# A change to a kernel

A Trainium2 kernel in raw Bass. Each change is traced through the code before it is run; then its result is given, and at the end why.

## The inputs

From the reference program:

~~~python
kernel_name = 'mk_decoder_preln_d4_seqx_r8_e8f1c8'
~~~

The reference program's inputs, by name, type and shape:

~~~text
x: float32 [4, 512, 128]
ctx_1024: float32 [4, 32, 128]
L0_attn_W_kv: float32 [128, 32]
L0_attn_g_kv: float32 [32]
L0_attn_W_kdec: float32 [32, 128]
L0_attn_W_vdec: float32 [32, 128]
L0_attn_W_q: float32 [128, 64]
L0_attn_W_qdec: float32 [64, 128]
L0_attn_W_krope: float32 [128, 512]
L0_attn_W_qrope: float32 [64, 512]
L0_attn_W_o: float32 [128, 128]
L0_xattn_Wq: float32 [128, 128]
L0_xattn_bq: float32 [128]
L0_xattn_Wk: float32 [128, 128]
L0_xattn_bk: float32 [128]
L0_xattn_Wv: float32 [128, 128]
L0_xattn_bv: float32 [128]
L0_xattn_Wo: float32 [128, 128]
L0_xattn_bo: float32 [128]
L0_ffn_rms_weight: float32 [128]
L0_ffn_gate_w: float32 [8, 128]
L0_ffn_w1: float32 [8, 448, 128]
L0_ffn_w2: float32 [8, 128, 448]
L0_ffn_w3: float32 [8, 448, 128]
L1_attn_Wq: float32 [128, 128]
L1_attn_Wk: float32 [128, 128]
L1_attn_Wv: float32 [128, 128]
L1_attn_Wo: float32 [128, 128]
L1_xattn_Wq: float32 [128, 128]
L1_xattn_bq: float32 [128]
L1_xattn_Wk: float32 [128, 128]
L1_xattn_bk: float32 [128]
L1_xattn_Wv: float32 [128, 128]
L1_xattn_bv: float32 [128]
L1_xattn_Wo: float32 [128, 128]
L1_xattn_bo: float32 [128]
L1_ffn_gate_w: float32 [128, 64]
L1_ffn_shared_gate_w: float32 [128, 1]
L1_ffn_shared_gate_up_w: float32 [128, 512]
L1_ffn_shared_down_w: float32 [256, 128]
L1_ffn_expert_gate_up_w: float32 [64, 128, 128]
L1_ffn_expert_down_w: float32 [64, 64, 128]
L2_attn_w_q: float32 [128, 128]
L2_attn_w_k: float32 [128, 128]
L2_attn_w_v: float32 [128, 128]
L2_attn_w_o: float32 [128, 128]
L2_attn_rel_emb: float32 [65, 8]
L2_ffn_gate_w: float32 [128, 8]
L2_ffn_gate_b: float32 [8]
L2_ffn_w1: float32 [8, 128, 512]
L2_ffn_b1: float32 [8, 512]
L2_ffn_w2: float32 [8, 512, 128]
L2_ffn_b2: float32 [8, 128]
L2_ffn_ws1: float32 [128, 512]
L2_ffn_bs1: float32 [512]
L2_ffn_ws2: float32 [512, 128]
L2_ffn_bs2: float32 [128]
L3_attn_wq: float32 [128, 64]
L3_attn_wk: float32 [128, 64]
L3_attn_wv: float32 [128, 64]
L3_attn_fcq_w: float32 [64, 1024]
L3_attn_fcq_b: float32 [1024]
L3_attn_fck_w: float32 [64, 1024]
L3_attn_fck_b: float32 [1024]
L3_attn_fcv_w: float32 [64, 1024]
L3_attn_fcv_b: float32 [1024]
L3_attn_fco_w: float32 [1024, 128]
L3_attn_fco_b: float32 [128]
L3_xattn_Wq: float32 [128, 128]
L3_xattn_bq: float32 [128]
L3_xattn_Wk: float32 [128, 128]
L3_xattn_bk: float32 [128]
L3_xattn_Wv: float32 [128, 128]
L3_xattn_bv: float32 [128]
L3_xattn_Wo: float32 [128, 128]
L3_xattn_bo: float32 [128]
L3_ffn_router_w: float32 [16, 128]
L3_ffn_bias: float32 [16]
L3_ffn_gate_w: float32 [16, 128, 128]
L3_ffn_up_w: float32 [16, 128, 128]
L3_ffn_down_w: float32 [16, 128, 128]
L3_ffn_sh_gate_w: float32 [128, 256]
L3_ffn_sh_up_w: float32 [128, 256]
L3_ffn_sh_down_w: float32 [256, 128]
~~~

## The kernel

This version passes the check below. Parts that the changes do not touch are left out, as marked.

~~~python
import numpy as np
import concourse.bass as bass
from concourse import mybir
from contextlib import ExitStack
F32 = mybir.dt.float32
BF16 = mybir.dt.bfloat16
F32R = mybir.dt.float32r
ALU = mybir.AluOpType
ACT = mybir.ActivationFunctionType
AX = mybir.AxisListType
B, S, D, H, M = 4, 512, 128, 16, 32
T = B * S
NC = 4
NEG = -1.0e30
class Pack:
    def __init__(self):
        self.at, self.n = {}, 0
# ... lines 18 to 121 left out
def pack_inputs(a):
    L, C = layouts()
    tabs = rope_tables()
    def fill(p, vals):
# ... lines 126 to 156 left out
    E = a["L2_attn_rel_emb"]
# ... lines 158 to 166 left out
    b1 = np.concatenate([a["L2_ffn_b1"].reshape(32, 128), a["L2_ffn_bs1"].reshape(4, 128)], 0).T
# ... lines 168 to 200 left out
    up = np.concatenate([a["L2_ffn_w1"].transpose(1, 0, 2).reshape(128, 32, 128), a["L2_ffn_ws1"].reshape(128, 4, 128)], 1)
# ... lines 202 to 217 left out
    def __init__(self, sem, step=1):
        self.sem, self.step, self.n, self.at = sem, step, 0, {}
    def up(self, key):
        self.n += self.step
        assert self.at.get(key, self.n) == self.n, key
        self.at[key] = self.n
        return self.sem, self.step
# ... lines 225 to 236 left out
    def then_inc(self, sem, n):
        return self
class Eng:
    def __init__(self, e):
        self.e, self.seen = e, {}
    def wait_ge(self, sem, v):
        if self.e is not None and self.seen.get(sem.name, 0) < v:
            self.e.wait_ge(sem, v)
            self.seen[sem.name] = v
    def matmul(self, o, l, r, start=True, stop=True):
        return self.e.matmul(o, l, r, start=start, stop=stop) if self.e else Unwritten()
    def transpose(self, o, i, identity):
        n = i.shape[0]
        return self.e.transpose(o, i, identity[0:n, 0:n]) if self.e else Unwritten()
    def activation(self, o, i, f, bias=0.0, scale=1.0, accum=None):
        if not self.e:
            return Unwritten()
        if accum is None:
            return self.e.activation(o, i, f, bias=bias, scale=scale)
        return self.e.activation(o, i, f, bias=bias, scale=scale, accum_out=accum)
    def tt(self, o, a, b, op):
        return self.e.tensor_tensor(o, a, b, op) if self.e else Unwritten()
# ... lines 259 to 266 left out
    def copy(self, o, i):
        return self.e.tensor_copy(o, i) if self.e else Unwritten()
# ... lines 269 to 297 left out
    def __init__(self, items):
        self.items, self.taken, self.of, self.before = items, [], {}, {}
    def take(self, key):
        n = len(self.taken)
        self.of[key] = self.items[n % len(self.items)]
        self.before[key] = self.taken[n - len(self.items)] if n >= len(self.items) else None
        self.taken.append(key)
        return self.of[key]
# ... lines 306 to 308 left out
    def __init__(self, items):
        super().__init__(items)
        self.last, self.out, self.turn, self.at = [None] * len(items), [False] * len(items), 0, {}
    def take(self, key):
        while self.out[self.turn % len(self.items)]:
            self.turn += 1
            assert self.turn < 100000, key
        i = self.at[key] = self.turn % len(self.items)
        self.turn += 1
        self.of[key], self.before[key], self.last[i], self.out[i] = self.items[i], self.last[i], key, True
        return self.of[key]
# ... lines 320 to 323 left out
        for what, i in order:
# ... lines 325 to 330 left out
def R(ap):
    return ap.bitcast(F32R)
def ch(c):
    return slice(c * 512, (c + 1) * 512)
def tile(c):
    return slice(c * 128, (c + 1) * 128)
class Stage:
    def __init__(self, tag):
        self.tag = tag
# ... lines 340 to 349 left out
class Kit:
    def __init__(self, nc, ins, ctx):
        self.nc, self.ins, self.ctx = nc, ins, ctx
# ... lines 353 to 356 left out
        self.lnT = self.sb("lnT_sb", T)
# ... lines 358 to 369 left out
        self.banks = ctx.enter_context(nc.psum_tensor("ps", [128, 8 * 512], F32))
        self.ps = [self.banks[:, ch(i)] for i in range(8)]
        self.areas = 0
        self.summed = self.event("summed")
        self.exped = self.event("exped")
        self.made_a = self.event("made_a")
        self.maxed = self.event("maxed")
        self.made_v = self.event("made_v")
        self.made_g = self.event("made_g")
# ... lines 379 to 388 left out
    def cst(self, name):
        at, r, c = self.C.at[name]
        return self.wc[0:r, at:at + c]
# ... lines 392 to 394 left out
class Area:
    def __init__(self, k, *more, parts=0):
        n, k.areas = k.areas, k.areas + 1
        self.parts, self.np, self.nr = None, 0, parts
        if parts:
            with k.nc.sbuf_tensor(f"parts{n}", [128, parts], F32) as p:
                with k.nc.sbuf_tensor(f"work{n}", [128, WK - parts], F32) as w:
                    pass
            self.parts = p
        else:
            with k.nc.sbuf_tensor(f"work{n}", [128, WK], F32) as w:
                pass
        self.seg = [[w, 0, WK - parts]] + [list(x) for x in more]
    def part(self, cols):
        self.np += cols
        assert self.np <= self.nr, self.np
        return self.parts[:, self.np - cols:self.np]
    def skip(self, n):
        self.seg[0][1] = n
    def get(self, cols, rows=128):
        for x in self.seg:
            if x[1] + cols <= x[2]:
                x[1] += cols
                return x[0][0:rows, x[1] - cols:x[1]]
        raise ValueError(("no room", cols, self.seg))
    def ring(self, n, cols, rows=128):
        return Slots([self.get(cols, rows) for _ in range(n)])
    def parting(self, n, cols):
        return Slots([self.part(cols) for _ in range(n)])
class Norm(Stage):
    def __init__(self, k, tag):
        super().__init__(tag)
        self.k = k
        A = Area(k)
        self.buffers(A.get(T), A.get(16))
    def buffers(self, sq, r):
        ps = self.k.ps
        self.sq, self.r = sq, r
        self.spread, self.sums = Slots([ps[4], ps[5]]), Slots([ps[6], ps[7]])
# ... lines 434 to 461 left out
            ins = e.matmul(self.spread[c][:, tile(i)], view(self.r[:, 4 * c + i:4 * c + i + 1], [0, 128]), k.cst("id"))
# ... lines 463 to 501 left out
    def __init__(self, k, tag, hT, sq, r):
        Stage.__init__(self, tag)
        self.k, self.hT = k, hT
        self.buffers(sq, r)
# ... lines 506 to 537 left out
        A = Area(k)
# ... lines 539 to 541 left out
        ps = k.ps
        self.Sb, self.Tb, self.Ob, self.Mb = Slots([ps[0], ps[1]]), Slots([ps[2], ps[3]]), Slots([ps[4], ps[5]]), Slots([ps[6], ps[7]])
# ... lines 544 to 546 left out
        self.order = [("query", 0)]
# ... lines 548 to 589 left out
        for what, i in self.order:
# ... lines 591 to 603 left out
                    ins = e.transpose(self.Tb[i][:, tile(c)], self.P[i][:, tile(c)], k.cst("id"))
# ... lines 605 to 624 left out
        for what, i in self.order:
# ... lines 626 to 651 left out
        for what, i in self.order:
# ... lines 653 to 677 left out
        for what, i in self.order:
# ... lines 679 to 684 left out
    def __init__(self, k, tag):
        super().__init__(tag)
        self.k = k
        A = Area(k)
        self.Q, self.kT, self.Kb, self.Vb = A.get(4 * 544), A.get(128), A.get(2048), A.get(2048)
        self.cr, self.P = A.get(2048), [A.get(520) for _ in range(2)]
        self.cv, self.wk, self.e_, self.sl = A.get(520), A.get(520), A.get(512), A.get(512)
        self.wx, self.WS, self.s = A.get(544), A.get(4 * 537), A.get(32)
        self.O = [A.get(512) for _ in range(2)]
        self.Mb = [k.ps[6], k.ps[7]]
        self.Pb, self.Eb = [k.ps[1], k.ps[2], k.ps[3]], [k.ps[4], k.ps[5]]
        self.shifts = k.event("shifts", 16)
    def pe(self, e):
        k, t = self.k, self.tag
        Mb = self.Mb
# ... lines 700 to 812 left out
    def __init__(self, k, tag):
        super().__init__(tag)
        self.k = k
        A = Area(k)
        self.a = [A.get(512, rows=32) for _ in range(2)]
# ... lines 818 to 837 left out
    def __init__(self, k, tag, tabs):
        super().__init__(k, tag)
        self.tabs = tabs
        a = Area(k)
        a.skip(WK - 2048 * len(tabs))
        self.raw = [a.get(2048) for _ in tabs]
        self.picks = k.event("picks_" + tag, 16)
# ... lines 845 to 852 left out
class Attention(Stage):
    def __init__(self, k, tag, l, nJ, nR, by_query, causal, lag):
        super().__init__(tag)
        self.k, self.l, self.nJ, self.nR, self.by_query, self.causal, self.lag = k, l, nJ, nR, by_query, causal, lag
        self.order = []
        self.obias, self.rel = None, None
    def buffers(self, A):
        ps = self.k.ps
        self.Sb, self.Tb, self.Ob, self.Mb = Slots(ps[0:3]), Slots(ps[3:5]), Slots(ps[5:6]), Banks(ps[6:8])
# ... lines 862 to 864 left out
    shared = {"wide": "scaled", "output": "added"}
    def units(self, bt):
# ... lines 867 to 871 left out
    def plan(self):
        order, nJ, nR = self.order, self.nJ, self.nR
        LAG, PVLAG = self.lag
        batches = [(b, r, cb) for b in range(B) for r in range(nR) for cb in range(4)]
        bg, pend, pvq, n = [], [], [], [0]
# ... lines 877 to 928 left out
    def ahead(self, batches):
# ... lines 930 to 952 left out
    def pe(self, e):
        k, t, W = self.k, self.tag, 128 // self.nJ
        self.begin_pe(e)
        for what, i in self.order:
# ... lines 957 to 968 left out
                    ins = e.transpose(self.Tb[i][:, tile(kt)], self.P[i][:, tile(kt)], k.cst("id"))
# ... lines 970 to 992 left out
                    ins = e.matmul(X[:, tile(c)], self.wide[:, tile(c)], k.cst("id"))
# ... lines 994 to 1009 left out
        for what, i in self.order:
# ... lines 1011 to 1039 left out
        ins = e.activation(o, i, ACT.Copy) if made is k.made_a else e.copy(o, i)
        ins.then_inc(*made.up((t, "turned", u)))
    def dve(self, e):
        k, t, nJ = self.k, self.tag, self.nJ
        self.begin_dve(e)
        turns, W = 0, 128 // self.nJ
        before = None
        for what, i in self.order:
# ... lines 1048 to 1085 left out
        for what, i in self.order:
# ... lines 1087 to 1091 left out
class Attention2(Attention):
    def __init__(self, k):
        super().__init__(k, "attn2", 2, 4, 4, True, True, (4, 1))
        self.shared = self.shared | {"turn": "turn read", "sine": "sine read", "value": "value", "stack": "stack read", "near": "near",
                                     "weights": "weights", "near values": "near values", "near output": "near output"}
        A = Area(k, (k.fw, 0, k.FN), (k.wr[1], 2560, k.WR[1]), parts=11264)
        self.K, self.Q = A.parting(2, 2048), A.parting(1, 2048)
        self.nat = A.part(2048)
        self.Qz, self.HL = A.parting(4, 512), A.parting(2, 512)
        self.tmp, self.qf, self.kf = A.get(512), A.get(512), A.get(512)
        self.rel = Near(self, A)
        self.V = A.ring(2, 544)
        self.picks = PickNorm(k, "norm_attn2", [("nat", self.nat)])
        self.buffers(A)
        self.plan()
# ... lines 1107 to 1147 left out
    def ahead(self, batches):
# ... lines 1149 to 1174 left out
        if what in ("turn", "sine", "value", "stack", "near", "weights", "near values", "near output"):
            self.free(e, name)
            X = self.Mb[name]
        if what in ("turn", "sine"):
# ... lines 1179 to 1190 left out
        elif what in ("near", "weights", "near values", "near output"):
# ... lines 1192 to 1212 left out
        ins = e.activation(o, X, ACT.Copy) if made is k.made_a else e.copy(o, X)
# ... lines 1214 to 1249 left out
        elif what in ("near", "weights", "near output"):
            self.rel.dve(e, what, i)
    def prepare_pool(self, e, what, i):
        k, t = self.k, self.tag
        if what == "halves":
            b, a = i
            o, hi, lo = self.qf if a == "q" else self.kf, self.HL[b, a, "hi"], self.HL[b, a, "lo"]
# ... lines 1257 to 1278 left out
        for what, i in self.order:
# ... lines 1280 to 1285 left out
class Near:
    def __init__(self, a, A):
        k = a.k
        self.k, self.t = k, a.tag
        self.sk = [k.dram(f"sk{i}", [128, 1024]) for i in range(2)]
        self.spd = [k.dram(f"sp{i}", [128, 1024]) for i in range(2)]
        self.skw, self.skr = [k.event(f"skw{i}", 16) for i in range(2)], [k.event(f"skr{i}", 16) for i in range(2)]
        self.spw, self.spr = [k.event(f"spw{i}", 16) for i in range(2)], [k.event(f"spr{i}", 16) for i in range(2)]
        self.cleared = k.event("cleared", 16)
        self.BT = [A.get(2560) for _ in range(2)]
        self.PW = k.wr[1][:, 0:2560]
        self.R, self.PS = A.get(512), A.ring(2, 512)
        self.eq, self.ev, self.XT, self.rT = A.get(512), A.get(512), A.get(512), A.get(128)
# ... lines 1299 to 1304 left out
        for what in ("weights", "near values", "near output"):
# ... lines 1306 to 1312 left out
    def span(self, qt):
        lo = 32 if qt == 0 else 0
        return lo, 128 * qt - 32 + lo, 160 - lo
    def last(self, br):
# ... lines 1317 to 1361 left out
                ins = e.transpose(X[:, tile(c)], self.PS[i][:, tile(c)], k.cst("id"))
# ... lines 1363 to 1395 left out
        before = (b, qt - 2) if qt > 1 else (b - 1, qt + 2)
# ... lines 1397 to 1408 left out
    def least_dve(self, e, u, qt, h, X):
        k, t = self.k, self.t
        a = k.stages["attn2"]
        lo, c, n = self.span(qt)
# ... lines 1413 to 1419 left out
    def pool(self, e, bt):
# ... lines 1421 to 1424 left out
        lo, c, n = self.span(qt)
# ... lines 1426 to 1441 left out
        before = (b, qt - 2) if qt > 1 else (b - 1, qt + 2)
# ... lines 1443 to 1455 left out
class Turned(Stage):
    def __init__(self, k, tag, l, nG, nP, causal):
        super().__init__(tag)
        self.k, self.l, self.nG, self.nP, self.causal = k, l, nG, nP, causal
        self.order = []
        self.kts = (3, 2, 1, 0) if causal else (0, 1, 2, 3)
        self.obias = None
        self.pitch = 128 // (2 * nP)
        self.single = False
        self.rest = 1
        self.fill = (0, 1)
    def buffers(self, A, nO=6, nW=6):
# ... lines 1468 to 1470 left out
        self.Ob, self.Mb = Slots([k.ps[6]]), Banks([k.ps[7]])
# ... lines 1472 to 1474 left out
    shared = {"turned": "inverse", "wide": "scaled", "output": "added"}
    def plan(self, ahead, lag=3):
        nP, order = self.nP, self.order
        groups = [(b, g) for b in range(B) for g in range(self.nG)]
        steps = 4 * nP
        units = [bg + (t, p) for bg in groups for t in range(4) for p in range(nP)]
# ... lines 1481 to 1488 left out
        while n < len(units) + steps + lag or self.running or pv:
# ... lines 1490 to 1497 left out
            if pv and pv[0][0] <= n:
                v, last = pv.pop(0)[1:]
# ... lines 1500 to 1538 left out
    def use(self, what, i, read=None):
# ... lines 1540 to 1585 left out
    def last(self, bg):
# ... lines 1587 to 1590 left out
    def first(self, t):
# ... lines 1592 to 1596 left out
    def pe(self, e):
        k, t, W, nH = self.k, self.tag, self.pitch, 2 * self.nP
        for what, i in self.order:
# ... lines 1600 to 1627 left out
                    ins = e.transpose(X[:, tile(c)], self.wide[:, tile(c)], k.cst("id"))
# ... lines 1629 to 1639 left out
    def both_pe(self, e, u, v):
# ... lines 1641 to 1657 left out
        for n in range(max(len(terms) for _, terms, _, _, _ in work)):
            for X, terms, mask, key, old in work:
                if n < len(terms):
                    if n == 0 and old is not None:
                        e.wait_ge(*k.exped[old])
                    last = n == len(terms) - 1 and not self.causal
# ... lines 1664 to 1679 left out
            ins = e.transpose(X[:, tile(c)], self.O[i][:, tile(c)], self.k.cst("id"))
# ... lines 1681 to 1691 left out
            ins = e.transpose(X[:, tile(c)], self.M[i][:, tile(c)], k.cst("id"))
# ... lines 1693 to 1696 left out
        for what, i in self.order:
# ... lines 1698 to 1729 left out
    def dve(self, e):
        k, t, at = self.k, self.tag, self.at
        self.clear_dve(e)
        before = None
        for what, i in self.order:
            if what == "both":
# ... lines 1736 to 1739 left out
                M = self.M[b, g]
# ... lines 1741 to 1747 left out
            elif what == "low maxima":
                M, n = self.M[i], 8 * self.nP
                hi, lo = view(M[:, at:], [self.pitch, n]), view(M[:, at + 1:], [self.pitch, n])
# ... lines 1751 to 1786 left out
        for what, i in self.order:
# ... lines 1788 to 1795 left out
class Eights(Turned):
    shared = Turned.shared | {"maxima": "maxima"}
    at = 24
    def stacks(self, A, nK, nQ=2):
# ... lines 1800 to 1835 left out
    def stack_pe(self, e, i, parts):
# ... lines 1837 to 1840 left out
        for n, a in enumerate("qk"):
            hi, lo = parts[a]
# ... lines 1843 to 1866 left out
class Attention1(Eights):
    shared = Eights.shared | {"value": "value"}
    def __init__(self, k):
        super().__init__(k, "attn1", 1, 4, 2, False)
        A = Area(k, (k.fw, 0, k.FN), parts=10768)
        self.stacks(A, 4, 3)
        self.single, self.rest = True, 2
        self.HL = A.parting(8, 512)
        self.nat = A.part(2048)
        self.tmp, self.f = A.ring(2, 512), A.ring(2, 512)
        self.picks = PickNorm(k, "norm_attn1", [("nat", self.nat)])
        self.buffers(A)
        self.plan(1, 5)
# ... lines 1880 to 1943 left out
    def prepare_pool(self, e, what, i):
        k, t = self.k, self.tag
        if what == "rope":
            b, a = i
            o, hi, lo = self.f[i], self.HL[b, a, "hi"], self.HL[b, a, "lo"]
# ... lines 1949 to 1955 left out
class Attention0(Eights):
    shared = Eights.shared | {"kv": "kv", "norm": "norm", "query": "query", "content": "content", "value": "value"}
    def __init__(self, k):
        super().__init__(k, "attn0", 0, 4, 2, True)
        A = Area(k, (k.fw, 0, k.FN), parts=15888)
        self.stacks(A, 3)
        self.HL = A.parting(12, 512)
        self.nat = A.part(2048)
        self.CL = A.parting(8, 512)
        self.picks = PickNorm(k, "norm_attn0", [("nat", self.nat)])
        self.buffers(A)
        self.single, self.fill = True, (5, 4)
        self.kvn, self.qc = A.get(512, rows=32), A.get(512)
        self.f, self.tmp, self.cf = A.ring(2, 512), A.ring(2, 512), A.ring(2, 512)
        self.s, self.v = A.get(512, rows=32), A.get(512, rows=32)
        self.plan(1)
# ... lines 1972 to 2041 left out
        if what in ("kv", "norm", "query", "content", "value"):
# ... lines 2043 to 2084 left out
        if what in ("kv", "norm", "query", "content"):
# ... lines 2086 to 2121 left out
    def prepare_pool(self, e, what, i):
        k, t = self.k, self.tag
        if what == "content":
            b, a = i
            hi, lo = self.CL[b, a, "hi"], self.CL[b, a, "lo"]
# ... lines 2127 to 2131 left out
        elif what == "rope":
            b, g, a = i
            o, hi, lo = self.f[i], self.HL[b, g, a, "hi"], self.HL[b, g, a, "lo"]
# ... lines 2135 to 2143 left out
class Attention3(Turned):
    shared = {"turned": "scaled", "output": "added", "narrow": "narrow", "bias": "bias", "maxima": "maxima", "queries": "queries",
              "keys": "keys", "value": "value"}
    at = 0
    def __init__(self, k):
        super().__init__(k, "attn3", 3, 8, 1, False)
        A = Area(k, (k.fw, 0, k.FN), parts=9352)
        self.parts = {x: A.parting(4, 512) for x in ("qh", "ql", "kh", "kl")}
        self.mr, self.ones, self.ml = A.parting(2, 512), A.part(128), A.part(8)
        self.V = A.ring(2, 4096)
        self.buffers(A, 8, 6)
        self.pair, self.Mb, self.rest = Slots([k.banks[:, 0:1024]]), Banks([k.ps[2], k.ps[3], k.ps[7]]), 3
        self.sum = A.ring(2, 1024)
        self.zqk, self.zv = A.ring(2, 512), A.ring(2, 512)
        self.qb, self.obias = A.get(8), A.get(1)
        self.order.append(("bias", 0))
        self.plan(1, 5)
# ... lines 2161 to 2279 left out
        elif what in ("queries", "keys"):
# ... lines 2281 to 2293 left out
        e.activation(w, w, ACT.Copy, scale=0.125).then_inc(*k.made_a.up((t, "query weights")))
# ... lines 2295 to 2308 left out
        elif what in ("queries", "keys"):
# ... lines 2310 to 2323 left out
    def prepare_dve(self, e, what, i):
# ... lines 2325 to 2331 left out
        elif what in ("queries", "keys"):
            X, hi, lo = self.Mb[what, i], self.parts[what[0] + "h"], self.parts[what[0] + "l"]
# ... lines 2334 to 2356 left out
class Sparse(Stage):
# ... lines 2358 to 2364 left out
        self.spread = [k.event(f"places{i}", 16) for i in range(3)]
        self.fetched = [k.event(f"fetched{i}", 16) for i in range(4)]
        A, A1 = Area(k, parts=5 * T + 3 * 256), Area(k)
        rows = A.get(16 * 192)
# ... lines 2369 to 2462 left out
    def add_pe(self, e, p, i):
        k, t = self.k, self.tag
        e.wait_ge(*k.made_v[t, "output parts", p])
# ... lines 2466 to 2469 left out
    def begin_act(self, e):
# ... lines 2471 to 2476 left out
        for c in range(NC):
            e.wait_ge(*k.summed[t, "shared gate", c])
            e.activation(self.gate[:, ch(c)], k.ps[4 + c % 2][:, :], ACT.Sigmoid).then_inc(*k.made_a.up((t, "shared gate", c)))
        for i in range(8):
            e.wait_ge(*k.summed[t, "shared hidden", i])
            e.wait_ge(*k.made_g[t, "product", i - 2])
            e.activation(self.SS[i % 2], k.ps[4][:, :], ACT.Silu).then_inc(*k.made_a.up((t, "hidden", i)))
            e.wait_ge(*k.summed[t, "shared up", i])
            e.activation(self.SU[i % 2], k.ps[5][:, :], ACT.Copy).then_inc(*k.made_a.up((t, "up", i)))
        for c in range(NC):
            e.wait_ge(*k.summed[r.tag, "rows", c])
            e.activation(self.places[:, ch(c)], k.ps[(6, 7, 4, 5)[c]][0:64, :], ACT.Copy).then_inc(*k.made_a.up((t, "rows", c)))
    def act(self, e):
        k, t = self.k, self.tag
        self.begin_act(e)
        for n in self.steps():
            if self.due(n - 2):
# ... lines 2494 to 2496 left out
                e.activation(self.X[p % 3], self.bank(0), ACT.Copy).then_inc(*k.made_a.up((t, "turned", p)))
                e.wait_ge(*k.made_v[t, "output parts", p - 4])
                for h in range(2):
                    r = slice(64 * h, 64 * h + 64)
                    x = 128 + 2 * p + h
                    e.activation(self.w[p % 4][r, :], self.G[p % 4][r, x:x + 1], ACT.Copy).then_inc(*k.made_a.up((t, "weight", p, h)))
            if self.due(n - 3):
                p = n - 3
                e.wait_ge(*k.summed[t, "down", p])
                e.wait_ge(*k.made_a[t, "weight", p, 1])
                e.wait_ge(*k.summed[t, "added", p - 3, 1])
                e.activation(R(self.Y[p % 3][:, 0:128]), self.bank(3), ACT.Copy, scale=self.w[p % 4]
                             ).then_inc(*k.made_a.up((t, "output parts", p)))
            if self.due(n - 2):
                p = n - 2
                e.wait_ge(*k.summed[t, "gate", p])
                e.wait_ge(*k.made_v[t, "hidden", p - 3])
                e.wait_ge(*k.made_v[t, "apart", p % 3])
                for h in range(2):
                    r = slice(64 * h, 64 * h + 64)
                    e.activation(self.S[p % 3][r, r], self.bank(1)[r, r], ACT.Silu).then_inc(*k.made_a.up((t, "gate", p, h)))
    def match_dve(self, e, p):
        k, t = self.k, self.tag
        e.wait_ge(*self.spread[p % 3][p])
        e.wait_ge(*self.coded["in"])
        if p > 1:
            e.wait_ge(*k.summed[t, "shared down", NC - 1])
        e.wait_ge(*k.summed[t, "added", p - 5, 1])
        e.match(R(self.C[p % 5]), self.B[p % 3], k.cst("place"), self.code, self.acc[p % 4]).then_inc(*k.made_v.up((t, "matched", p)))
    def dve(self, e):
        k, t = self.k, self.tag
        self.r.dve(e)
        for i in range(3):
            e.memset(self.S[i], 0.0).then_inc(*k.made_v.up((t, "apart", i)))
        for n in self.steps():
            if self.due(n):
# ... lines 2533 to 2535 left out
                e.copy(self.at[n % 4], self.acc[n % 4]).then_inc(*k.made_v.up((t, "token", n)))
            if self.due(n - 3):
                p = n - 3
                y = self.Y[p % 3]
                e.wait_ge(*k.made_a[t, "output parts", p])
                e.stt(R(y[:, 128:256]), self.bank(3), self.w[p % 4], y[:, 0:128], ALU.mult, ALU.subtract
                      ).then_inc(*k.made_v.up((t, "output parts", p)))
            if self.due(n - 2):
                p = n - 2
                e.wait_ge(*k.summed[t, "up", p])
                e.wait_ge(*k.made_a[t, "gate", p, 1])
                e.wait_ge(*k.summed[t, "down", p - 3])
                e.tt(self.F[p % 3], self.S[p % 3], self.bank(2), ALU.mult).then_inc(*k.made_v.up((t, "hidden", p)))
# ... lines 2549 to 2556 left out
    def begin_pool(self, e):
# ... lines 2558 to 2560 left out
        for c in range(NC):
            g = self.gate[:, ch(c)]
            e.wait_ge(*k.made_a[t, "shared gate", c])
            e.tt(g, g, self.code[:, ch(c)], ALU.mult).then_inc(*k.made_g.up((t, "shared gate", c)))
        for i in range(8):
            f = self.SF[i % 4]
            e.wait_ge(*k.made_a[t, "hidden", i])
            e.wait_ge(*k.made_a[t, "up", i])
            if i > 3:
                e.wait_ge(*k.summed[t, "shared down", i // 2 - 2])
            e.tt(f, self.SS[i % 2], self.SU[i % 2], ALU.mult).then_inc(*k.made_g.up((t, "half product", i)))
            e.wait_ge(*k.made_g[t, "half product", i])
            e.wait_ge(*k.made_g[t, "shared gate", NC - 1])
            e.tt(f, f, self.gate[:, ch(i // 2)], ALU.mult).then_inc(*k.made_g.up((t, "product", i)))
    def pool(self, e):
        k, t = self.k, self.tag
        self.begin_pool(e)
        for n in self.steps():
            if self.due(n):
# ... lines 2580 to 2584 left out
                e.gather(self.G[n % 4], self.tab, self.at[n % 4]).then_inc(*self.fetched[n % 4].up(n))
    def sp(self, e):
# ... lines 2587 to 2599 left out
        for p in range(self.N):
            e.wait_ge(*k.made_v[t, "matched", p - 3])
            for h in range(2):
                e.dma_start(self.B[p % 3][64 * h:64 * h + 64, :], bass.AP(self.pos.tensor, (2 * p + h) * T, [[0, 64], [1, T]])
                            ).then_inc(*self.spread[p % 3].up(p if h else (p, 0)))
# ... lines 2605 to 2607 left out
class Routing(Stage):
    def __init__(self, k, tag, l, A1, x, E, wT):
        super().__init__(tag)
        self.k, self.l, self.x, self.E, self.wT = k, l, x, E, wT
        self.Mb = [k.ps[6], k.ps[7]]
        self.steps = 0
        self.lg, self.w, self.sel = A1.get(16 * E), A1.get(16 * E), A1.get(16 * E)
        self.st = A1.get(32 + 128)
        self.gate = None
        self.bias = None
    def v3(self, s):
        return view(s, [self.E, 16], [1, self.E])
    def b3(self, s):
        return view(s, [1, 16], [0, self.E])
# ... lines 2622 to 2624 left out
        key = key or (self.tag, "chain", self.steps)
        ins.then_inc(*k.made_v.up(key))
        e.wait_ge(*k.made_v[key])
    def logits_dve(self, e):
        k, t, E = self.k, self.tag, self.E
        self.steps = 0
# ... lines 2631 to 2641 stand in the diff
        e.activation(self.w, self.w, ACT.Exp).then_inc(*k.exped.up((t, "w")))
    def act(self, e):
        self.exp_act(e)
    def shift_dve(self, e):
        self.step(e, e.reduce(self.st[:, 0:16], self.v3(self.lg), ALU.max))
        self.step(e, e.tt(self.v3(self.w), self.v3(self.lg), self.b3(self.st[:, 0:16]), ALU.subtract), (self.tag, "shifted"))
    def rank_dve(self, e, o, v, E, kk, t1, t2):
        vi, vj = view(v, [E, 16], [1, E], [0, E]), view(v, [E, 16], [0, E], [1, E])
        sh = ([E * E, 16], [E, E], [1, E])
        self.step(e, e.tt(view(t1, *sh), vj, vi, ALU.is_equal))
        self.step(e, e.tt(view(t1, *sh), view(t1, *sh), view(self.k.cst(f"lt{E}"), [0, 16], [E, E], [1, E]), ALU.mult))
        self.step(e, e.tt(view(t2, *sh), vj, vi, ALU.is_gt))
        self.step(e, e.tt(view(t1, *sh), view(t1, *sh), view(t2, *sh), ALU.add))
        self.step(e, e.reduce(view(o, [E, 16], [1, E]), view(t1, *sh), ALU.add))
# ... lines 2656 to 2660 left out
        self.step(e, e.reciprocal(st[:, 16:32], st[:, 16:32]))
        self.step(e, e.tt(self.v3(self.w), self.v3(self.w), self.b3(st[:, 16:32]), ALU.mult), key)
    def store_sp(self, e, scr, sem, rows):
        k, t = self.k, self.tag
        e.wait_ge(*k.made_v[t, "rows", NC - 1])
# ... lines 2666 to 2673 stand in the diff
        e.wait_ge(*self.k.exped[self.tag, "w"])
        self.rank_dve(e, self.sel, self.w, 8, 2, self.t1, self.t2)
        self.norm_dve(e, (self.tag, "weights"))
class Routing2(Routing):
    def __init__(self, k, A, x):
        super().__init__(k, "route2", 2, A, x, 8, A.get(T, 8))
        self.W = A.ring(2, T)
        self.t1, self.t2 = A.get(1024), A.get(1024)
        self.bias = k.wt(2, "gateb")
    def choose_dve(self, e):
        self.shift_dve(e)
        self.rank_dve(e, self.sel, self.lg, 8, 2, self.t1, self.t2)
        e.wait_ge(*self.k.exped[self.tag, "w"])
        self.norm_dve(e, (self.tag, "weights"))
class Routing1(Routing):
    def __init__(self, k, A1, rows):
        super().__init__(k, "route1", 1, A1, k.lnT, 64, None)
        self.er, self.rows = A1.get(1024), rows
        self.mbf = A1.get(512).bitcast(BF16)
    def logits_pe(self, e):
        k, t, E = self.k, self.tag, self.E
# ... lines 2695 to 2708 left out
    def rows_pe(self, e, c, bank):
        k, t, E = self.k, self.tag, self.E
        e.wait_ge(*k.made_v[t, "taken", 1])
        for i in range(4):
            ins = e.transpose(bank[0:64, tile(i)], self.er[:, (4 * c + i) * E:(4 * c + i) * E + E], k.cst("id"))
        ins.then_inc(*k.summed.up((t, "rows", c)))
    def choose_dve(self, e):
        k, t, st, E = self.k, self.tag, self.st, 64
# ... lines 2717 to 2727 left out
        self.step(e, e.tt(view(self.rows[:, 128:], [192, 16], [1, E]), self.v3(self.w), self.b3(st[:, 16:32]), ALU.mult),
# ... lines 2729 to 2734 left out
    def dve(self, e):
        k, t, E = self.k, self.tag, self.E
        self.steps = 0
        for n in range(2):
            e.wait_ge(*k.summed[t, "logits", n])
            self.step(e, e.copy(self.lg[:, ch(n)], self.Mb[n][:, :]), (t, "logits", n))
        self.choose_dve(e)
class Each:
    def __init__(self, k, tag, names):
        self.of = {n: k.event(f"{tag}_{n}", 16) for n in names}
    def up(self, name):
        return self.of[name].up(name)
    def __getitem__(self, name):
# ... lines 2748 to 2755 stand in the diff
        k, t = self.k, self.tag
        e.wait_ge(*k.made_v[t, "logits"])
        e.activation(self.lg, self.lg, ACT.Sigmoid).then_inc(*k.exped.up((t, "w")))
    def choose_dve(self, e):
        k, t = self.k, self.tag
        s, gs, gq, pm = self.s, self.gs, self.gq, self.pm
        e.wait_ge(*k.exped[t, "w"])
        self.step(e, e.tt(self.v3(s), self.v3(self.lg), view(k.wt(3, "bias"), [0, 16], [1, 16]), ALU.add))
        col = lambda i: view(s[:, i:i + 1], [4, 64])
        first = True
        for i in range(4):
            for j in range(i + 1, 4):
                self.step(e, e.tt(gs if first else pm, col(i), col(j), ALU.add))
                if not first:
                    self.step(e, e.tt(gs, gs, pm, ALU.max))
                first = False
# ... lines 2772 to 2782 left out
        self.step(e, e.tt(self.sel, self.t1, s, ALU.not_equal))
        self.step(e, e.tt(self.w, self.lg, self.sel, ALU.mult))
        self.step(e, e.reduce(st[:, 0:16], self.v3(self.w), ALU.add))
        self.step(e, e.ts(st[:, 0:16], st[:, 0:16], 1e-20, ALU.add))
        self.step(e, e.reciprocal(st[:, 16:32], st[:, 0:16]))
# ... lines 2788 to 2794 stand in the diff
        self.w = 3 if gated else 2
        self.W = route.W
        self.spread = [k.event(f"spread{l}_{i}", 16) for i in range(2)]
# ... lines 2798 to 2804 stand in the diff
        fill = [(u, c) for u in list(shared) + list(range(ahead)) for c in range(NC)]
        main = [(u, c) for u in range(ahead, len(units)) if u not in shared for c in range(NC)]
        self.shared, self.ahead, self.filled, self.main = list(shared), ahead, fill, main
        self.last = fill[-1]
        self.group, groups = {}, []
        for u in range(len(units)):
            if units[u] is not None:
                if not groups or groups[-1] != units[u]:
                    groups.append(units[u])
                    self.W.take(len(groups) - 1)
# ... lines 2815 to 2849 stand in the diff
        for what, u, c in self.order:
            if what in ("fill", "up"):
                self.G.take((u, c))
                self.S.take((u, c))
                if gated:
                    (self.U0 if what == "fill" else self.U).take((u, c))
# ... lines 2856 to 2868 stand in the diff
        if r.bias is not None:
            e.matmul(bank[:, 0:16 * E], k.cst("ones")[0:1, :], view(r.bias, [0, 16], [1, E]), stop=False)
        for i in range(16):
# ... lines 2872 to 2886 stand in the diff
        e.wait_ge(*k.ffn[self.l]["in"])
        e.wait_ge(*k.made_a[t, "hidden", self.G.before[uc]])
        e.matmul(self.G[uc][:, :], self.weights(u, 0), self.x[:, ch(c)]).then_inc(*k.summed.up((t, "gate", u, c)))
        if self.gated:
            e.wait_ge(*k.made_a[t, "copied", self.U0.before[uc]])
            e.matmul(self.U0[uc][:, :], self.weights(u, 1), self.x[:, ch(c)]).then_inc(*k.summed.up((t, "up", u, c)))
    def up_pe(self, e, u, c):
        k, t = self.k, self.tag
# ... lines 2895 to 2911 stand in the diff
            e.wait_ge(*k.made_g[t, "product", uc])
        elif uc in self.filled:
# ... lines 2914 to 2920 stand in the diff
        k = self.k
        for what, u, c in self.order:
# ... lines 2923 to 2929 stand in the diff
                if self.l == 2 and (u, c) == self.main[0]:
                    for i in range(NC):
                        e.wait_ge(*k.made_v["route2", "rows", i])
                        e.matmul(k.ps[i][:, :], k.wt(2, "b2"), self.wT[0:8, ch(i)], start=False, stop=False)
                self.up_pe(e, u, c)
            elif what == "down":
                self.down_pe(e, u, c)
    def hidden_act(self, e, u, c):
        k, t = self.k, self.tag
        uc, p = (u, c), self.S.before[u, c]
        e.wait_ge(*k.summed[t, "gate", u, c])
        if not self.gated and p is not None:
            e.wait_ge(*k.summed[(t, "down") + p])
        elif p in self.filled:
            e.wait_ge(*k.made_g[t, "product", p])
        elif p is not None:
            e.wait_ge(*k.made_v[t, "product", p])
        b = 0.0 if self.bias is None else k.wt(self.l, self.bias, u, u + 1)
        e.activation(self.S[uc], self.G[uc][:, :], self.fn, bias=b).then_inc(*k.made_a.up((t, "hidden", uc)))
    def copied_act(self, e, u, c):
        k, t = self.k, self.tag
        uc = (u, c)
        e.wait_ge(*k.summed[t, "up", u, c])
        if self.F.before[uc] is not None:
            e.wait_ge(*k.summed[(t, "down") + self.F.before[uc]])
        e.activation(self.F[uc], self.U0[uc][:, :], ACT.Copy).then_inc(*k.made_a.up((t, "copied", uc)))
    def act(self, e):
# ... lines 2957 to 2968 stand in the diff
                self.route.act(e)
            elif what == "fill":
                self.hidden_act(e, u, c)
                if self.gated:
# ... lines 2973 to 2981 stand in the diff
        for what, u, c in self.order:
            uc = (u, c)
            if what == "part":
# ... lines 2985 to 2994 stand in the diff
                if self.F.before[uc] is not None:
                    e.wait_ge(*k.summed[(t, "down") + self.F.before[uc]])
                e.tt(self.F[uc], self.S[uc], self.U[uc][:, :], ALU.mult).then_inc(*k.made_v.up((t, "product", uc)))
        for c in range(NC):
            x = k.xT[:, ch(c)]
            e.wait_ge(*k.summed[t, "down", self.downs[-1][0], c])
# ... lines 3001 to 3006 left out
    def pool(self, e):
        k, t = self.k, self.tag
        for uc in self.filled if self.gated else ():
            e.wait_ge(*k.made_a[t, "copied", uc])
            e.tt(self.F[uc], self.F[uc], self.S[uc], ALU.mult).then_inc(*k.made_g.up((t, "product", uc)))
        if self.l == 0:
            for c in range(NC):
                x = k.xT[:, ch(c)]
                e.tt(x, x, k.lnT[:, ch(c)], ALU.add).then_inc(*k.made_g.up((t, "sum", c)))
        for what, u, c in self.order:
            if what in ("weigh", "up"):
                g = self.group[u]
                s = (self.F if what == "weigh" else self.S)[u, c]
                e.wait_ge(*(k.made_g[t, "product", (u, c)] if what == "weigh" else k.made_a[t, "hidden", (u, c)]))
                e.wait_ge(*self.spread[g % 2][g])
                e.tt(s, s, self.W[g][:, ch(c)], ALU.mult).then_inc(*k.made_g.up((t, "weighed", (u, c))))
    def sp(self, e):
        k, t = self.k, self.tag
# ... lines 3025 to 3030 stand in the diff
            for i, r in enumerate(rows):
                e.dma_start(self.W[g][i * c:i * c + c, :], bass.AP(self.scr.tensor, r * T, [[0, c], [1, T]])
                            ).then_inc(*self.spread[g % 2].up(g if i == len(rows) - 1 else (g, i)))
def ffn_stages(k, l):
# ... lines 3035 to 3041 stand in the diff
        before.append(RootMean(k, "root_mean", hT, r.W.items[1], A.get(16)))
# ... lines 3043 to 3054 stand in the diff
        self.k = k
    def dve(self, e):
        k = self.k
        for o, i in ((k.cmb, k.cm[:, :]), (k.idb, k.cst("id")), (k.trib, k.cst("tri")), (k.oneb, k.cst("ones"))):
            e.copy(o[:, :], i)
def build(nc, ins, out, dbg=None):
# ... lines 3061 to 3067 left out
    parts = [[Shared(k), a0.picks, a0], [Norm(k, "norm_cross0"), Cross(k, "cross0", 0, True)], ffn_stages(k, 0),
# ... lines 3069 to 3071 left out
    n = sum(len(x) for x in parts)
# ... lines 3073 to 3158 left out
~~~

## The check

Each version is built for the chip and then run in the instruction-level simulator with its race detector on. The run must end, and the outputs must be finite and agree with the reference within bounds. A version can fail by a data race, a semaphore race, a deadlock, NaN or inf, wrong values, a read of memory that it has not written, or a refusal by the build. The simulator fills memory that was never written with NaN and refuses most reads of bytes that still belong to an earlier tile.

## Change 1, to the kernel above

~~~diff
--- before.py
+++ after.py
@@ -2631,11 +2631,10 @@
         e.wait_ge(*k.summed[t, "logits", 0])
         self.step(e, e.copy(self.lg, self.Mb[1][:, 0:16 * E]), (t, "logits"))
         self.choose_dve(e)
-    def rows_dve(self, e):
+    def row_dve(self, e, c):
         k, t, E = self.k, self.tag, self.E
-        for c in range(NC):
-            e.wait_ge(*k.summed[t, "rows", c])
-            e.copy(self.wT[0:E, ch(c)], self.Mb[1][0:E, :]).then_inc(*k.made_v.up((t, "rows", c)))
+        e.wait_ge(*k.summed[t, "rows", c])
+        e.copy(self.wT[0:E, ch(c)], self.Mb[1][0:E, :]).then_inc(*k.made_v.up((t, "rows", c)))
     def exp_act(self, e):
         k, t = self.k, self.tag
         e.wait_ge(*k.made_v[t, "shifted"])
@@ -2666,8 +2665,8 @@
         e.dma_start(scr[0:rows, :], self.wT[0:rows, :]).then_inc(*sem.up("rows"))
 class Routing0(Routing):
     def __init__(self, k, A, x):
-        super().__init__(k, "route0", 0, A, x, 8, A.get(T, 8))
         self.W = A.ring(2, T)
+        super().__init__(k, "route0", 0, A, x, 8, self.W.items[1])
         self.t1, self.t2 = self.W.items[0][:, 0:1024], self.W.items[0][:, 1024:2048]
     def choose_dve(self, e):
         self.shift_dve(e)
@@ -2748,8 +2747,8 @@
         return self.of[name][name]
 class Routing3(Routing):
     def __init__(self, k, A, x):
-        super().__init__(k, "route3", 3, A, x, 16, A.get(T, 16))
         self.W = A.ring(2, T)
+        super().__init__(k, "route3", 3, A, x, 16, self.W.items[1])
         self.s, self.gs, self.gq, self.pm = A.get(256), A.get(64), A.get(64), A.get(64)
         self.t1, self.t2 = A.get(256), A.get(256)
     def act(self, e):
@@ -2788,7 +2787,7 @@
         self.step(e, e.tt(self.v3(self.w), self.v3(self.w), self.b3(st[:, 16:32]), ALU.mult))
         self.step(e, e.ts(self.w, self.w, 2.5, ALU.mult), (t, "weights"))
 class Experts(Stage):
-    def __init__(self, k, l, A, route, x, hidden, units, shared, ahead, rows_at, fn, gated, bias=None):
+    def __init__(self, k, l, A, route, x, hidden, units, shared, ahead, rows_at, fn, gated, bias=None, split=0):
         super().__init__(f"experts{l}")
         self.k, self.l, self.x, self.route, self.units, self.fn, self.gated, self.bias = k, l, x, route, units, fn, gated, bias
         self.wT = route.wT
@@ -2798,7 +2797,9 @@
         self.stored = k.event(f"stored{l}", 16)
         self.scr = k.dram(f"w{l}", [16, T])
         self.S, self.F = A.ring(4 if gated else 6, 512), A.ring(hidden, 512) if gated else None
-        self.H = A.parting(3, 256 * (self.w - 1))
+        self.m = 128 * (self.w if split else self.w - 1)
+        self.split = split
+        self.H, self.A = A.parting(4 if split else 3, 2 * self.m), A.parting(split, 1024)
         self.G = Slots([k.ps[i] for i in ([4, 5] if gated else [4, 5, 6])])
         self.U0, self.U = Slots([k.ps[6]]), Slots([k.ps[6], k.ps[7]])
         self.xh, self.xl = A.part(T), A.part(T)
@@ -2815,35 +2816,37 @@
                 self.group[u] = len(groups) - 1
         self.groups = groups
         n = sorted({u for u, c in main})
+        self.parted = [uc for uc in main if split and uc[1] % 2]
+        for uc in self.parted:
+            self.A.take(uc)
         self.order = [("part", u, 0) for u in n[:2]] + [("logits", 0, 0)]
         for u in n:
             self.H.take(u)
         pend = []
         for i, uc in enumerate(fill):
-            if i == rows_at:
-                self.order.append(("rows", 0, 0))
+            if 0 <= i - rows_at < NC:
+                self.order.append(("rows", 0, i - rows_at))
             self.order.append(("fill", *uc))
             if uc[0] in self.shared:
                 pend.append(uc)
                 if len(pend) > 2:
                     self.order.append(("down", *pend.pop(0)))
         self.order += [("down", *uc) for uc in pend]
-        if rows_at >= len(fill):
-            self.order.append(("rows", 0, 0))
         first, pend = [uc for uc in fill if uc[0] not in self.shared], []
         self.first = list(first)
         for i, (u, c) in enumerate(main):
             if c == 1 and n.index(u) + 2 < len(n):
                 self.order.append(("part", n[n.index(u) + 2], 0))
-            if first:
-                self.order.append(("weigh", *first[0]))
+            for uc in first[:4]:
+                self.order.append(("weigh", *uc))
                 pend.append(first.pop(0))
             self.order.append(("up", u, c))
+            if i > 1 and main[i - 2] in self.parted:
+                self.order.append(("parts", *main[i - 2]))
             pend.append((u, c))
-            m = 2
-            while len(pend) > 2 and m:
+            while len(pend) > (4 if split else 2):
                 self.order.append(("down", *pend.pop(0)))
-                m -= 1
+        self.order += [("parts", *uc) for uc in main[-2:] if uc in self.parted]
         self.order += [("down", *uc) for uc in pend]
         self.downs = [(u, c) for what, u, c in self.order if what == "down"]
         self.last_of = {self.group[u]: (u, c) for what, u, c in self.order if what == "weigh" or what == "up"}
@@ -2856,13 +2859,12 @@
                     self.F.take((u, c))
     def weights(self, u, i):
         return self.k.fw[:, (u * self.w + i) * 128:(u * self.w + i) * 128 + 128]
-    def three(self, e, o, u, i, c):
-        h, n = self.H[u], 128 * (self.w - 1)
+    def three(self, e, o, u, i, hi, lo, start=True, stop=True):
+        h, n = self.H[u], self.m
         wh, wl = R(h[:, i * 128:i * 128 + 128]), R(h[:, n + i * 128:n + i * 128 + 128])
-        hi, lo = R(self.xh[:, ch(c)]), R(self.xl[:, ch(c)])
-        e.matmul(o, wh, hi, start=True, stop=False)
-        e.matmul(o, wh, lo, start=False, stop=False)
-        return e.matmul(o, wl, hi, start=False, stop=True)
+        e.matmul(o, wh, R(hi), start=start, stop=False)
+        e.matmul(o, wh, R(lo), start=False, stop=False)
+        return e.matmul(o, wl, R(hi), start=False, stop=stop)
     def logits_pe(self, e):
         k, r = self.k, self.route
         bank, E = r.Mb[1], r.E
@@ -2872,15 +2874,14 @@
             ins = e.matmul(bank[:, i * E:i * E + E], self.x[:, tile(i)], k.wt(self.l, "gate"), start=r.bias is None,
                            stop=r.bias is None or i == 15)
         ins.then_inc(*k.summed.up((r.tag, "logits", 0)))
-    def rows_pe(self, e):
+    def row_pe(self, e, c):
         k, r = self.k, self.route
         E = r.E
         e.wait_ge(*k.made_v[r.tag, "weights"])
-        for c in range(NC):
-            e.wait_ge(*k.made_v[r.tag, "rows", c - 1])
-            for i in range(4):
-                ins = e.transpose(r.Mb[1][0:E, tile(i)], r.w[:, (4 * c + i) * E:(4 * c + i) * E + E], k.cst("id"))
-            ins.then_inc(*k.summed.up((r.tag, "rows", c)))
+        e.wait_ge(*k.made_v[r.tag, "rows", c - 1])
+        for i in range(4):
+            ins = e.transpose(r.Mb[1][0:E, tile(i)], r.w[:, (4 * c + i) * E:(4 * c + i) * E + E], k.cst("id"))
+        ins.then_inc(*k.summed.up((r.tag, "rows", c)))
     def fill_pe(self, e, u, c):
         k, t = self.k, self.tag
         uc = (u, c)
@@ -2895,17 +2896,24 @@
         uc = (u, c)
         e.wait_ge(*k.made_v[t, "part", u])
         e.wait_ge(*k.made_a[t, "hidden", self.G.before[uc]])
-        self.three(e, self.G[uc][:, :], u, 0, c).then_inc(*k.summed.up((t, "gate", u, c)))
+        self.three(e, self.G[uc][:, :], u, 0, self.xh[:, ch(c)], self.xl[:, ch(c)]).then_inc(*k.summed.up((t, "gate", u, c)))
         if self.gated:
             if self.U.before[uc] is not None:
                 e.wait_ge(*k.made_v[t, "product", self.U.before[uc]])
             else:
                 e.wait_ge(*k.made_a[t, "copied", self.last])
                 e.wait_ge(*k.made_v[self.route.tag, "rows", NC - 1])
-            self.three(e, self.U[uc][:, :], u, 1, c).then_inc(*k.summed.up((t, "up", u, c)))
+            self.three(e, self.U[uc][:, :], u, 1, self.xh[:, ch(c)], self.xl[:, ch(c)]).then_inc(*k.summed.up((t, "up", u, c)))
     def down_pe(self, e, u, c):
         k, t = self.k, self.tag
         uc = (u, c)
+        first, last = u == self.downs[0][0], u == self.downs[-1][0]
+        if uc in self.parted:
+            a = self.A[uc]
+            e.wait_ge(*k.made_v[t, "parts", uc])
+            self.three(e, k.ps[c][:, :], u, self.w - 1, a[:, 0:512], a[:, 512:1024], first, last
+                       ).then_inc(*k.summed.up((t, "down", u, c)))
+            return
         if not self.gated:
             e.wait_ge(*(k.made_a[t, "hidden", uc] if u in self.shared else k.made_g[t, "weighed", uc]))
         elif u in self.shared:
@@ -2914,7 +2922,6 @@
             e.wait_ge(*k.made_g[t, "weighed", uc])
         else:
             e.wait_ge(*k.made_v[t, "product", uc])
-        first, last = u == self.downs[0][0], u == self.downs[-1][0]
         e.matmul(k.ps[c][:, :], self.weights(u, self.w - 1), (self.F if self.gated else self.S)[uc], start=first, stop=last
                  ).then_inc(*k.summed.up((t, "down", u, c)))
     def pe(self, e):
@@ -2923,7 +2930,7 @@
             if what == "logits":
                 self.logits_pe(e)
             elif what == "rows":
-                self.rows_pe(e)
+                self.row_pe(e, c)
             elif what == "fill":
                 self.fill_pe(e, u, c)
             elif what == "up":
@@ -2957,12 +2964,12 @@
         k, t = self.k, self.tag
         for c in range(NC):
             e.activation(R(self.xh[:, ch(c)]), self.x[:, ch(c)], ACT.Copy).then_inc(*k.made_a.up((t, "upper", c)))
-        m = 128 * (self.w - 1)
+        m = self.m
         for what, u, c in self.order:
             if what == "part":
                 e.wait_ge(*k.ffn[self.l]["in"])
                 if self.H.before[u] is not None:
-                    e.wait_ge(*k.summed[t, "up" if self.gated else "gate", self.H.before[u], NC - 1])
+                    e.wait_ge(*k.summed[t, "down" if self.split else "up" if self.gated else "gate", self.H.before[u], NC - 1])
                 e.activation(R(self.H[u][:, 0:m]), k.fw[:, u * self.w * 128:u * self.w * 128 + m], ACT.Copy
                              ).then_inc(*k.made_a.up((t, "part", u)))
             elif what == "logits":
@@ -2973,9 +2980,15 @@
                     self.copied_act(e, u, c)
             elif what == "up":
                 self.hidden_act(e, u, c)
+            elif what == "parts":
+                a = self.A[u, c]
+                e.wait_ge(*(k.made_v[t, "product", (u, c)] if self.gated else k.made_g[t, "weighed", (u, c)]))
+                if self.A.before[u, c] is not None:
+                    e.wait_ge(*k.summed[(t, "down") + self.A.before[u, c]])
+                e.activation(R(a[:, 0:512]), (self.F if self.gated else self.S)[u, c], ACT.Copy).then_inc(*k.made_a.up((t, "parts", (u, c))))
     def dve(self, e):
         k, t = self.k, self.tag
-        m = 128 * (self.w - 1)
+        m = self.m
         for c in range(NC):
             e.wait_ge(*k.made_a[t, "upper", c])
             e.tt(R(self.xl[:, ch(c)]), self.x[:, ch(c)], self.xh[:, ch(c)], ALU.subtract).then_inc(*k.made_v.up((t, "lower", c)))
@@ -2985,10 +2998,15 @@
                 e.wait_ge(*k.made_a[t, "part", u])
                 e.tt(R(self.H[u][:, m:2 * m]), k.fw[:, u * self.w * 128:u * self.w * 128 + m], self.H[u][:, 0:m], ALU.subtract
                      ).then_inc(*k.made_v.up((t, "part", u)))
+            elif what == "parts":
+                a = self.A[uc]
+                e.wait_ge(*k.made_a[t, "parts", uc])
+                e.tt(R(a[:, 512:1024]), (self.F if self.gated else self.S)[uc], a[:, 0:512], ALU.subtract
+                     ).then_inc(*k.made_v.up((t, "parts", uc)))
             elif what == "logits":
                 self.route.logits_dve(e)
             elif what == "rows":
-                self.route.rows_dve(e)
+                self.route.row_dve(e, c)
             elif what == "up" and self.gated:
                 e.wait_ge(*k.made_g[t, "weighed", uc])
                 e.wait_ge(*k.summed[t, "up", u, c])
@@ -3025,6 +3043,8 @@
         self.route.store_sp(e, self.scr, self.stored, self.route.E)
         e.wait_ge(*self.stored["rows"])
         for g, rows in enumerate(self.groups):
+            if g == 1:
+                e.wait_ge(*self.spread[0][0])
             if self.W.before[g] is not None:
                 e.wait_ge(*k.made_g[t, "weighed", self.last_of[self.W.before[g]]])
             c = 128 // len(rows)
@@ -3035,7 +3055,7 @@
     before = [Norm(k, f"norm_ffn{l}")]
     if l == 1:
         return before + [Sparse(k)]
-    A = Area(k, parts=2 * T + 3 * (256 if l == 2 else 512))
+    A = Area(k, parts=2 * T + (4 * 512 + 3 * 1024 if l == 2 else 3 * 512))
     if l == 0:
         hT = A.get(T)
         r = Routing0(k, A, hT)
@@ -3043,12 +3063,12 @@
         units = []
         for p in range(4):
             units += [[2 * p]] * 3 + [[2 * p, 2 * p + 1]] + [[2 * p + 1]] * 3
-        return before + [Experts(k, 0, A, r, hT, 10, units, [], 2, 8, ACT.Silu, True)]
+        return before + [Experts(k, 0, A, r, hT, 14, units, [], 3, 7, ACT.Silu, True)]
     if l == 2:
         units = [[u // 4] for u in range(32)] + [None] * 4
-        return before + [Experts(k, 2, A, Routing2(k, A, k.lnT), k.lnT, 0, units, range(32, 36), 0, 10, ACT.Gelu, False, "b1")]
+        return before + [Experts(k, 2, A, Routing2(k, A, k.lnT), k.lnT, 0, units, range(32, 36), 0, 9, ACT.Gelu, False, "b1", 3)]
     units = [[e] for e in range(16)] + [None] * 2
-    return before + [Experts(k, 3, A, Routing3(k, A, k.lnT), k.lnT, 7, units, range(16, 18), 1, 12, ACT.Silu, True)]
+    return before + [Experts(k, 3, A, Routing3(k, A, k.lnT), k.lnT, 11, units, range(16, 18), 2, 10, ACT.Silu, True)]
 class Shared(Stage):
     def __init__(self, k):
         super().__init__("shared")
~~~

### Trace

1. Hunks in order.
 - `rows_dve` becomes `row_dve(e, c)`, one chunk per call (bank `Mb[1]` = ps[7], `wT`).
 - Routing0 and Routing3: `wT` becomes `self.W.items[1]`, no longer its own T columns.
 - Experts: new `split`, `self.m`, rings `H` (4 or 3) and `A`.
 - Order: rows spread over fills, up to four weighs per trip, new "parts" entries, pending limit 4 when split.
 - `three` takes hi, lo, start, stop; `rows_pe` becomes `row_pe`; `down_pe` gets a parted branch into ps[c].
 - ACT, DVE: "parts" code; the `H` reuse wait becomes "down" when split.
 - SP: an extra wait at `g == 1`.
 - `ffn_stages`: parts sizes, F depths 10→14 and 7→11, `ahead` 2→3 and 1→2, `rows_at`, and split 3 for layer 2.

2. Rows schedule. Is every chunk emitted? `if 0 <= i - rows_at < NC` needs rows_at+3 < len(fill). Layer 0: 12 fills, rows at 7..10. Layer 2: 16 fills, 9..12. Layer 3: 2 shared + 2 ahead = 16 fills, 10..13. All four come out, so dropping the `rows_at >= len(fill)` block loses nothing. `row_pe` waits `made_v[r.tag, "rows", c - 1]`, so ps[7] is refilled only after the DVE copy. For chunk 0 the wait on "weights" follows the logits copy in the DVE chain. U also uses ps[7], but `up_pe` waits "rows", NC - 1 on first use, and fills use ps[4], ps[5], ps[6] only.

3. `wT` over `W.items[1]`. Who overwrites it? SP stores `wT[0:rows]`, then `e.wait_ge(*self.stored["rows"])` precedes every W load, so the g=1 load into items[1] follows the completed read; the Trainium skill's DMA page says that only the full semaphore increment means the data has landed. Layer 2 reads `self.wT[0:8, ch(i)]` on PE later, but Routing2 keeps its own `A.get(T, 8)`. In layer 0, `RootMean` gets `r.W.items[1]` as sq. Its sum matmuls precede the row transposes on PE, matmuls complete in order, and `row_dve` waits on those transposes. RootMean's own body is left out. Setting `self.W` before the super call is harmless: the printed Routing constructor never assigns W. Routing0's t1 and t2 live in items[0], first loaded after "rows", hence after "weights".

4. SP's `self.spread[0][0]`. Group 0 has one row in every layer, so key 0 is raised by its only DMA. It depends on nothing later in SP order, so it cannot block forever.

5. Space. Layer 0: F grows 4*512 = 2048 columns, the separate wT of 2048 goes, net zero. Layer 3: the same. Layer 2: parts 4096+5120 = 9216; S 3072; W 4096; wT 2048; t1 and t2 2048; lg, w, sel 384; st 160; total 21024. Layer 0: parts 5632, hT 2048, W 4096, 544 small, S 2048, F 7168, 16; total 21552, which is what it took before the change. Layer 2 stays below that. Partings: H 4*512 + A 3*1024 + 2T match the declared parts; layers 0 and 3 take 3*512 + 2T.

6. Layer 0 order. F has 14 slots and 12 fills. Trip 0: weigh f0..f3, up m0, pend 5, downs f0, f1, f2. Trip 1: weigh f4..f7, up m1, downs f3, m0, f4, f5, f6. Trip 2 weighs f8..f11. Does F free in time? m2 is entry 14, before = f0, down already ordered; m5 waits f3, down at trip 1; m14 waits m0. W: `last_of[0]` is f11 at trip 2, group 1 (unit 3) sits in the other slot, and group 2 (unit 4) is first wanted at trip 4. Start flag: bank c opens with unit 0's down, and f3 leaves before any other c=3 entry. No cycle, and each bank starts once.

7. Layer 3 order. 16 fills, 8 shared, F of 11. Fill 11 waits down of fill 0, ordered at fill 2. Fill 15 waits fill 4, ordered at fill 6. m3 (entry 19) waits f8, popped on trip 0. On trip 0, up m0 is unit 2, group 2, slot 0: its load waits `last_of[0]` = (0,3), weighed just before in the pool order. Group 3 waits (1,3), weighed on trip 1.

8. Layer 2 split. m = 256, so `k.fw[:, u * self.w * 128 : ... + m]` takes both up and down weights, and `three` with i = w-1 = 1 reads h[:,128:256] and h[:,384:512], both written under "part". H reuse: the part of unit u+2 stands before up (u,1) and waits down (u-2,3). That down pops after up (u-1,3), and being parted it is itself the last H read. ACT must not wait on its own later work: parts (u-2,3) stand after up (u-1,1), earlier on ACT. Closed.

9. A ring of 3. Parted entries are c = 1 and 3, so A.before lies six mains back. Parts of main[i-2] after up i wait the down of main[i-8], popped after up i-4. S ring of 6: up i waits down of main[i-6], popped after up i-2, and its parts came after up i-4. That down waits `made_v[t, "parts", uc]`, so both readers of S, ACT and DVE, are done before the overwrite although PE now reads A. Key `(t, "down") + before` matches `(t, "down", u, c)`. Down of main[i-4] at trip i always follows parts of main[i-4] at trip i-2; in the tail, (31,3) gets its parts before the final downs, and (31,1) got its own at i = last.

10. Accumulation. Shared unit 32 starts banks 0..3 before the main loop, so b2 and the parted matmuls run with start False. `three` passes start only to its first matmul and stop only to its last; u = 31 closes each bank. A's halves are both written through `R(...)`, like xh and xl, so the float32r operands have rounded writers, and hi·hi + hi·lo + lo·hi keeps the precision of the gate path.

11. Engine dispatch. PE's chain tests "up" and "down" and ignores "parts"; pool tests "weigh" and "up". DVE takes "parts" with an `uc` set at the loop head, after waiting `made_a` parts, hence after weighed. `A.parting(0, 1024)` gives an empty ring that nothing takes from when split is 0.

12. Weighing. No fault followed from a step. The riskiest access is the `wT` write into `W.items[1]` against the W loads, closed by `e.wait_ge(*self.stored["rows"])`; next is S reuse behind parts, closed by the "parts" wait in `down_pe`. The stage hand-over and RootMean are unseen. The forecast is that the version passes.

Verdict before the run: it passes the check (chance of passing: 83 in 100).

### Result

The version passed the check. It also gave the right result on a Trainium2 chip.

## Why change 1 passed

A near version deadlocked:

~~~text
DeadlockException: Deadlock detected!
simulate(): machine quiescent with 77 timeline(s) still parked — deadlock:
  core 0 I-10842: parked on SemWait { wait: SyncWait { sync_type: semaphore, id: 104, ant_name: Some("s_made_v"), wait_mode: sem_ge_imm, wait_value: Some(1391), wait_reg: None }, receive_overhead_ns: 29 }
  core 0 I-1
~~~

From that version to this one:

~~~diff
--- before.py
+++ after.py
@@ -2800,5 +2800,5 @@
         self.m = 128 * (self.w if split else self.w - 1)
         self.split = split
-        self.H, self.A = A.parting(3, 2 * self.m), A.parting(split, 1024)
+        self.H, self.A = A.parting(4 if split else 3, 2 * self.m), A.parting(split, 1024)
         self.G = Slots([k.ps[i] for i in ([4, 5] if gated else [4, 5, 6])])
         self.U0, self.U = Slots([k.ps[6]]), Slots([k.ps[6], k.ps[7]])
@@ -3056,5 +3056,5 @@
     if l == 1:
         return before + [Sparse(k)]
-    A = Area(k, parts=2 * T + (3 * 512 + 3 * 1024 if l == 2 else 3 * 512))
+    A = Area(k, parts=2 * T + (4 * 512 + 3 * 1024 if l == 2 else 3 * 512))
     if l == 0:
         hT = A.get(T)
~~~

The tightest place is the reuse of `H` in the split layer, where ACT waits `"down" if self.split`. With four slots, `H.before[u+2]` is u-2. The part of u+2 stands before up (u,1). Down (u-2,3) follows up (u-1,3), and its parts follow up (u-1,1), so ACT's own share lies earlier in its order. `A.parting(4 if split else 3, 2 * self.m)` keeps this so, and the `4 * 512` pays for it.

With three slots the same wait names down (u-1,3). First case, u = 1: the part of unit 3 stands before up (1,1), main 5, and waits down (0,3), main 3. That down needs parts (0,3), which stand on ACT after main 5. ACT waits for its own later instruction. PE can still issue up to main 7, then stops at `e.wait_ge(*k.made_v[t, "parts", uc])`. The parked I-10842 waits on `s_made_v` for 1391, likely this PE wait; the message names neither engine nor key.

The deciding rule comes from the code: an in-order stream cannot pass a wait that needs its own later increment. The message shows the deadlock; the cycle is derived from the code. This version also gave the right result on a chip; the near one on a chip: not run.

The trace in hindsight. The forecast was right. Step 8 decided it: it set `H` reuse as a question, placed "parts (u-2,3) stand after up (u-1,1), earlier on ACT", and closed it with the four-slot distance, the one that the near version lacks. Recounting the ring distances and orders leaves step 8 standing. Step 3's account of RootMean rested on left-out lines, and step 12 left it and the stage hand-over open. The simulator pass finds no fault there on the tested program, and the chip result agrees.

To carry over. When a buffer gains a later last reader and its reuse wait moves to that reader, count ring depth against pipeline lag: the wait must not need work that stands later on the waiting engine's own stream.
